# A change to a kernel

A Trainium2 kernel in raw Bass. Each change is traced through the code before it is run; then its result is given, and at the end why.

## The inputs

The reference program's inputs, by name, type and shape:

~~~text
x: float32 [6250, 128]
src: int32 [106250]
dst: int32 [106250]
edge_attr_64: float32 [106250, 64]
edge_weight: float32 [106250]
L0_gnn_We1: float32 [64, 128]
L0_gnn_be1: float32 [128]
L0_gnn_We2: float32 [128, 128]
L0_gnn_be2: float32 [128]
L0_gnn_Wt: float32 [1, 128]
L0_gnn_bt: float32 [128]
L0_gnn_Wn1: float32 [256, 128]
L0_gnn_bn1: float32 [128]
L0_gnn_Wn2: float32 [128, 128]
L0_gnn_bn2: float32 [128]
~~~

## The kernel

This version passes the check below. Parts that the changes do not touch are left out, as marked.

~~~python
from contextlib import ExitStack
import concourse.bass as bass
from concourse import mybir
ALU = mybir.AluOpType
ACT = mybir.ActivationFunctionType
AX_X = mybir.AxisListType.X
F32 = mybir.dt.float32
BF16 = mybir.dt.bfloat16
I32 = mybir.dt.int32
DVE_ENGINE = mybir.EngineType.DVE
PE_ENGINE = mybir.EngineType.PE
ACT_ENGINE = mybir.EngineType.Activation
P = 128
TILES = 4
GE = TILES * P
SG = 4
SE = SG * GE
W = 64
EPS = 1e-5
NEWTON = 3
NEWTON_START = 0x5f375a86
RSTD_STEPS = 3 + 3 * NEWTON
BT = 4
XCH = 2
RING = 4
PAIR = 2
PE2 = PAIR * GE
EF_LAG, MSG_LAG, H_LAG, SUM_LAG, ADD_LAG, SUPER_LAG = 1, 2, 3, 3, 4, 6
RAW, RAW_BEFORE = 8, 4
ORDER = [0, 2, 1, 3]
SRC_AT = 7
def gnn_kernel(nc, x, src, dst, edge_attr, edge_weight, We1, be1, We2, be2, Wt, bt, Wn1, bn1, Wn2, bn2, out):
    N, C = x.shape
    E, F = edge_attr.shape
    SUPERS = 1 + E // SE
    G = SUPERS * SG
    SHARED = SUPERS * SE - E
    PAIRS = G // PAIR
    BODY = 4
    SLOTS = PAIR * BODY
    TURNS = SUPERS // 2
    SPAN_TABLES = 4
    SUFFIX_STEPS = next(n for n in range(16) if 1 << n >= SUPERS)
    STEPS = PAIRS + SUPER_LAG - 1
    ROWS = [P, G - P]
    BN = BT * P
    FULL = N // BN
    LAST = N - FULL * BN
    BLOCKS = [(P, BT)] * FULL + [(LAST, 1)]
    CHUNKS = FULL // XCH
    JOBS = BLOCKS + [(P, BT)] * RAW_BEFORE
    ZERO = -(-(N + W) // len(BLOCKS))
    assert C == P and F == 64 and E % SE and SUPERS % 2 == 0 and P < G <= 2 * P
    assert FULL % XCH == 0 and 0 < LAST <= P and 0 < SHARED <= GE
    assert TILES * C == BT * C and BT * C == BN and RAW == 2 * SG == SLOTS and RAW_BEFORE == SG
    table = nc.dram_tensor("node_table", (N, C), F32).ap()
    spans_dram = nc.dram_tensor("spans_dram", (G, 2), I32).ap()
    with ExitStack() as ctx:
        def sb(name, shape, dt=F32):
            return ctx.enter_context(nc.sbuf_tensor(name, shape, dt))
        def psum(name, shape):
            return ctx.enter_context(nc.psum_tensor(name, shape, F32))
        def sem(name):
            return ctx.enter_context(nc.semaphore(name))
# ... lines 65 to 74 left out
        staged_own = sb("staged_own", [P, 3, BT * C])
        raw_own = sb("raw_own", [P, RAW - RAW_BEFORE, GE])
        acc = sb("acc", [P, 2, N + W])
        sums, counts = acc[:, 0, :], acc[:, 1, :]
# ... lines 79 to 83 left out
        src_e = sb("src_e", [P, G, TILES], I32)
        raw_e = sb("raw_e", [P, RAW, TILES], I32)
        dst_e = sb("dst_e", [P, G, TILES])
        dst_more = sb("dst_more", [P, TILES])
# ... lines 88 to 108 left out
        raw_rows = ([h[:, SLOTS - RAW_BEFORE + g, :] for g in range(RAW_BEFORE)]
                    + [raw_own[:, g, :] for g in range(RAW - RAW_BEFORE)])
        raw_pairs = [h[:, 4:6, :], h[:, 6:8, :], raw_own[:, 0:2, :], raw_own[:, 2:4, :]]
        xT = efw[:, :, :].rearrange("p a (b t n) -> p (a b) t n", b=2, t=BT)
# ... lines 113 to 116 left out
        psS = psum("psS", [P, 512])
        psE = psum("psE", [P, 2, GE])
        psM = psum("psM", [P, PAIR, GE])
        pair_sums = psS[:, 0:PAIR * W].rearrange("p (q w) -> p q w", q=PAIR)
        y_ps = psS[:, PAIR * W:PAIR * W + 2 * C]
        last_sums = [psS[:, 0:W], psT[:, 0:W]]
        xT_banks = [psT[:, :], psS[:, :]]
        table_banks = [psE[:, 0, :], psE[:, 1, :], psM[:, 0, :], psM[:, 1, :]]
        end_banks = [psM[:, 0, 0:C], psE[:, 1, 0:C], psH[:, 0, 0:C], psH[:, 1, 0:C]]
        ids_banks = [[psH[:, 0, :], psH[:, 1, :]], [psM[:, 0, :], psM[:, 1, :]]]
        raw_bank = psS[:, :]
        raw_xT = onehot[:, 1, :, :].rearrange("p t w -> p (t w)")
        wn1_in, weights_in, late_in, src_in, dst_in = (
            sem(n) for n in ("wn1_in", "weights_in", "late_in", "src_in", "dst_in"))
        x_in = [sem(f"x_in{i}") for i in range(CHUNKS + 1)]
        table_out = [sem(f"table_out{i}") for i in range(3)]
        span_out, spans_in = sem("span_out"), sem("spans_in")
        ea_in = [sem(f"ea_in{i}") for i in range(2)]
        ew_in = [sem(f"ew_in{i}") for i in range(2)]
        raw_e_in = [sem(f"raw_e_in{i}") for i in range(3)]
        raw_in = [sem(f"raw_in{i}") for i in range(RAW)]
        gather_in = [sem(f"gather_in{i}") for i in range(BODY)]
        last_gather_in = [sem(f"last_gather_in{i}") for i in range(1 + TILES)]
        y_out = sem("y_out")
        ident_ready, zero_ready, window_ids_ready, tables_zero = (
            sem(n) for n in ("ident_ready", "zero_ready", "window_ids_ready", "tables_zero"))
        xT_ps, xT_ready, table_ps, table_ready = (sem(n) for n in ("xT_ps", "xT_ready", "table_ps", "table_ready"))
        raw_xT_ps, raw_xT_ready, raw_ps, raw_ready = (
            sem(n) for n in ("raw_xT_ps", "raw_xT_ready", "raw_ps", "raw_ready"))
        src_cast, dst_cast, dst_moved = sem("src_cast"), sem("dst_cast"), sem("dst_moved")
        dst_shifted = sem("dst_shifted")
        src_ps, dst_ps, src_e_ready, dst_e_ready = (
            sem(n) for n in ("src_ps", "dst_ps", "src_e_ready", "dst_e_ready"))
        span_found, span_ready, spans_ready = (sem(n) for n in ("span_found", "span_ready", "spans_ready"))
        eaT_ps, eaT_ready, h1_ps, h1_ready, tw_ready = (
            sem(n) for n in ("eaT_ps", "eaT_ready", "h1_ps", "h1_ready", "tw_ready"))
        ef_ps, efw_ready, msg_ps, pre_ready, h_ready = (
            sem(n) for n in ("ef_ps", "efw_ready", "msg_ps", "pre_ready", "h_ready"))
        onehot_ready, hits_ready, last_counted = (sem(n) for n in ("onehot_ready", "hits_ready", "last_counted"))
        sum_ps, sums_ready, acc_added, y_copied = (
            sem(n) for n in ("sum_ps", "sums_ready", "acc_added", "y_copied"))
        last_pre, last_h = sem("last_pre"), sem("last_h")
        more_first, more_onehot, more_moved, more_hits, more_counted, more_sum, more_added = (
            sem(n) for n in ("more_first", "more_onehot", "more_moved", "more_hits", "more_counted", "more_sum",
                             "more_added"))
        staged, lowest_step, mean_var_ready = sem("staged"), sem("lowest_step"), sem("mean_var_ready")
        end_ps, end_y = sem("end_ps"), sem("end_y")
        mean_var = sb("mean_var", [P, BT + 1, 2])
        var, half, rstd, shift = (sb(n, [P, BT + 1]) for n in ("var", "half", "rstd", "shift"))
        bits = sb("bits", [P, BT + 1], I32)
        class Room:
            def __init__(self, name, rows, n, at, free, bank, sums, counts, y, x_at):
                self.rows, self.bank, self.sums, self.counts, self.y, self.x_at = rows, bank, sums, counts, y, x_at
                self.at = at
                self.stats = sb(f"{name}_stats", [rows, n, 6])
                self.y_ps, self.y_ready, self.stats_ready, self.moments_ready = (
                    sem(f"{name}_{what}") for what in ("y_ps", "y_ready", "stats_ready", "moments_ready"))
                self.rstd_step, self.shift_ready, self.y_done = (
                    sem(f"{name}_{what}") for what in ("rstd_step", "shift_ready", "y_done"))
                self.free = free
        def tiled(a):
            return a.rearrange("p (t c) -> p t c", c=C)
# ... lines 179 to 184 left out
        def by_block(a):
            return a[0:FULL * BN].rearrange("(b p t) c -> p b (t c)", p=P, t=BT), a[FULL * BN:N]
# ... lines 187 to 189 left out
        def wait(eng, semaphore, value):
            if not (isinstance(value, int) and value <= 0):
                eng.wait_ge(semaphore, value)
        def wait_table(eng):
            for r, n in enumerate((RING, RING, len(BLOCKS) - 2 * RING)):
                eng.wait_ge(table_out[r], 16 * n)
        def live(i, k, lag):
            return not isinstance(i, int) or 0 <= i * BODY + k - lag < PAIRS
        def upto(n):
            return min(n, PAIRS) if isinstance(n, int) else n
        def super_at(i, k):
            return i * 2 + (k - SUPER_LAG) // 2
        def super_live(i, k):
            return k % 2 == 0 and (not isinstance(i, int) or 0 <= super_at(i, k) < SUPERS)
        def super_place(k):
            return (k - SUPER_LAG) * PAIR % SLOTS
        checked = {}
        def straight_line(eng, step, finish):
            for s in range(STEPS):
                if s == BODY:
                    eng.wait_ge(spans_ready, SPAN_TABLES)
                    eng.nop(nofuse=True)
                step(s // BODY, s % BODY)
                finish(s // BODY, s % BODY)
        def main_loop(eng, engine, step, finish, end, held):
# ... lines 215 to 218 left out
            eng.wait_ge(spans_ready, SPAN_TABLES)
            eng.nop(nofuse=True)
            most = nc.values_load(widest_all[0:1, 0:1], engines=(engine,), min_val=0, max_val=N - 1)
            with eng.If(most < W):
# ... lines 223 to 245 left out
        STAGE, TILE, Y, SCALE, ROWS_AT = 0, 1, 3, 0, 1
        def count_blocks(eng, name):
            blocks = eng.alloc_register(name)
            eng.reg_mov(blocks, 0)
            return blocks
        def lowest_of(engine, i):
            return nc.values_load(lowest[0:1, bass.ds(i * 2 - 2, 1)], engines=(engine,), min_val=0, max_val=N - 1)
        def finish_one(eng, blocks, low, work, last):
            b = eng.snap(blocks, min_val=0, max_val=FULL)
            with eng.If(low - b * BN >= BN):
                work(eng.snap(blocks, min_val=0, max_val=FULL - 1))
                if last:
                    eng.reg_add(blocks, blocks, 1)
        def widest_of(engine, m):
            return nc.values_load(widest[0:1, bass.ds(m, 1)], engines=(engine,), min_val=0, max_val=N - 1)
        def span_of(engine, g):
            return (nc.values_load(spans[0:1, bass.ds(g, 1), 0], engines=(engine,), min_val=0, max_val=N - 1),
                    nc.values_load(spans[0:1, bass.ds(g, 1), 1], engines=(engine,), min_val=0, max_val=N - 1))
        def least_of(engine, g):
            return nc.values_load_multi_w_load_instructions(
                spans[0:1, bass.ds(g, PAIR), 0], engines=(engine,), min_val=0, max_val=N - 1,
                skip_runtime_bounds_check_because="the least of the group's nodes, which the inputs bound")[1]
        def by_group(a):
            return [a[E - SE:E].rearrange("(g e) -> g e", e=GE),
                    a[0:(P - SG) * GE].rearrange("(g e) -> g e", e=GE),
                    a[(P - SG) * GE:(G - SG) * GE].rearrange("(g e) -> g e", e=GE)]
# ... lines 272 to 279 left out
        N_WEIGHTS = len(loads_act) + len(loads_sp)
        @block.sync
        def _(sp):
            def load_x(c):
                sp.dma_start(x_sb[:, c * XCH:(c + 1) * XCH, :],
                             x_blocks[:, c * XCH:(c + 1) * XCH, :]).then_inc(x_in[c], 16)
            def load_rows(tile, a, landed):
                last, first, second = by_group(a)
                for to, of in ((tile[0:SG, 0, :], last), (tile[SG:P, 0, :], first), (tile[0:ROWS[1], 1, :], second)):
                    sp.dma_start(to, of).then_inc(landed, 16)
            def load_edges(slot, start):
                sp.dma_start(ea[slot][:, :, :],
                             edge_attr[bass.ds(start, SE), :].rearrange("(g p j) f -> p g (j f)", p=P, j=TILES))\
                    .then_inc(ea_in[slot], 16)
            def load_weights_of(slot, start):
                sp.dma_start(ew[slot][:, :, :].rearrange("p g e -> p (g e)"),
                             edge_weight[bass.ds(start, SE)].rearrange("(a e) -> a e", a=1).to_broadcast([P, SE]))\
                    .then_inc(ew_in[slot], 16)
            def load_raw_e(n, a, b):
                part = src[E - SE:E] if a < SG else src[0:SE]
                sp.dma_start(raw_e[:, a:b, :], part.rearrange("(g p j) -> p g j", p=P, j=TILES)
                             [:, a % SG:(b - 1) % SG + 1, :]).then_inc(raw_e_in[n], 16)
            load_raw_e(0, 0, 2)
# ... lines 303 to 313 left out
            for b, (rows, n) in enumerate(BLOCKS):
                sp.wait_ge(table_ready, b + 1)
                sp.dma_start(table_blocks[:, b, :] if b < FULL else table_last,
                             table_sb[b][0:rows, 0:n * C]).then_inc(table_out[min(b // RING, 2)], 16)
                if b == RING:
# ... lines 319 to 337 left out
        def _(pool):
            pool.memset(ident[:, :], 0.0).then_inc(ident_ready, 1)
            pool.wait_ge(ident_ready, 1)
            pool.affine_select(out=ident[:, :], in_=ident[:, :], compare_op=ALU.not_equal, fill=1.0,
                               base=0, pattern=[[-1, P]], channel_multiplier=1).then_inc(ident_ready, 1)
            pool.iota(window_ids[:, :], pattern=[[1, W]], base=0, channel_multiplier=0,
                      allow_small_or_imprecise_dtypes=True).then_inc(window_ids_ready, 1)
            pool.memset(zero_c[:, :], 0.0).then_inc(zero_ready, 1)
            def gather_rows(to, rows, index, landed):
                pool.indirect_dma_start(to, None, rows, bass.IndirectOffsetOnAxis(index, 0)).then_inc(landed, 16)
            for g in range(RAW):
                if g % 2 == 0 and g <= SG:
                    pool.wait_ge(raw_e_in[g // 2], 16)
                for t in range(TILES):
                    gather_rows(raw_rows[g][:, t * C:(t + 1) * C], x, raw_e[:, g, ORDER[t]:ORDER[t] + 1], raw_in[g])
            pool.wait_ge(src_e_ready, 2)
            wait_table(pool)
            for p in range(RAW // PAIR, PAIRS):
                if p >= RAW // PAIR + BODY:
                    pool.wait_ge(pre_ready, p - (BODY - 1))
                    pool.nop(nofuse=True)
                if p > RAW // PAIR:
                    pool.wait_ge(gather_in[(p - 1) % BODY], (p - 1) // BODY * (16 * TILES * PAIR))
                    pool.nop(nofuse=True)
                for q in range(PAIR):
                    for t in range(TILES):
                        if p < PAIRS - 1:
                            landed = gather_in[p % BODY]
                        else:
                            landed = last_gather_in[0 if q == 0 else 1 + t]
                        gather_rows(gathered[:, p % BODY * PAIR + q, t * C:(t + 1) * C], table,
                                    src_e[:, p * PAIR + q, t:t + 1], landed)
        @block.scalar
        def _(act):
            for to, of in loads_first:
                act.dma_start(to, of).then_inc(wn1_in, 16)
            for to, of in loads_act:
                act.dma_start(to, of).then_inc(weights_in, 16)
            act.wait_ge(zero_ready, 1)
            nc.scalar.activation(shift[:, 0:1], zero_c[:, :], ACT.Sigmoid).then_inc(full.y_done, 1)
            def zero_counts(b):
                at = slice(b * ZERO, min(N + W, (b + 1) * ZERO))
                nc.scalar.activation(counts[:, at], zero_c[:, :].to_broadcast([P, at.stop - at.start]), ACT.Copy)\
                    .then_inc(tables_zero, 1)
            for b, (rows, n) in enumerate(JOBS):
                act.wait_ge(xT_ps, b + 1)
                wait(act, table_ps, b - (RING - 1))
                nc.scalar.activation(xT[:, b % RING, 0:n, 0:rows],
                                     xT_banks[b % 2].rearrange("p (t n) -> p t n", t=BT)[:, 0:n, 0:rows],
# ... lines 387 to 391 left out
            def copy_sums(g, k):
                act.wait_ge(sum_ps, g + 1)
                nc.scalar.activation(found[:, k % BODY, :, 0, :], pair_sums, ACT.Copy).then_inc(sums_ready, 1)
            def copy_last_sums(q):
                act.wait_ge(sum_ps, PAIRS + q)
                nc.scalar.activation(found[:, (PAIRS - 1) % BODY, q, 0, :], last_sums[q], ACT.Copy)\
                    .then_inc(sums_ready, 1)
            def relu(at):
                return nc.scalar.activation(at, at, ACT.Relu)
            def last_step(at):
                act.wait_ge(last_pre, 1)
                relu(h[:, at, :]).then_inc(last_h, 1)
                copy_sums(PAIRS - 2, PAIRS - 2)
                for t in range(TILES):
                    act.wait_ge(last_pre, 2 + t)
                    relu(h[:, at + 1, t * C:(t + 1) * C]).then_inc(last_h, 1)
                    if t == TILES // 2 - 1:
                        copy_last_sums(0)
                copy_last_sums(1)
            def copy_raw(n):
                act.wait_ge(raw_xT_ps, n + 1)
                nc.scalar.activation(raw_xT, raw_bank, ACT.Copy).then_inc(raw_xT_ready, 1)
            def step(i, k):
                s = i * BODY + k
                if s >= PAIRS + 2:
                    if s == PAIRS + 2:
                        last_step((PAIRS - 1) % BODY * PAIR)
                    return
                if live(i, k, ADD_LAG):
                    copy_sums(s - ADD_LAG, k - ADD_LAG)
                if TILE < k <= TILE + BT // 2 and 1 <= i < TURNS:
                    if k == TILE + 1:
                        low["now"] = lowest_of(ACT_ENGINE, i)
                    finish_one(act, blocks, low["now"], lambda b: copy_tiles((k - TILE - 1) * 2), False)
                if live(i, k, H_LAG):
                    g = s - H_LAG
                    at = g % BODY * PAIR
                    act.wait_ge(pre_ready, g + 1)
                    relu(h[:, at:at + PAIR, :].rearrange("p q e -> p (q e)")).then_inc(h_ready, 1)
                if live(i, k, 0):
                    act.wait_ge(eaT_ps, s + 1)
                    nc.scalar.activation(eaT[:, k % 2, :], psT[:, :], ACT.Copy).then_inc(eaT_ready, 1)
                if s < RAW - RAW_BEFORE - 1:
                    copy_raw(s)
                if s == 0:
                    act.wait_ge(table_out[0], 16 * RING)
                    relu_h1(s)
                if s == 1:
                    act.wait_ge(table_out[1], 16 * RING)
                if live(i, k, 0):
                    if s < BODY:
                        for n in ([], [0], [1], [2, 3])[s]:
                            weigh(n)
                    else:
                        weigh(s)
                    if s:
                        relu_h1(s)
                if s == RAW - RAW_BEFORE - 2:
                    copy_raw(s + 1)
            def weigh(s):
                if s % 2 == 0:
                    act.wait_ge(ew_in[s // 2 % 2], s // BODY * 16 + 16)
                wait(act, efw_ready, s - 1)
                nc.scalar.activation(
                    tw[:, s % 2, :].rearrange("c (o i m) -> c o i m", o=2, i=2),
                    ew[s // 2 % 2][:, s % 2 * PAIR:(s % 2 + 1) * PAIR, :]
                    .rearrange("c q (p i o) -> c o i (q p)", i=2, o=2),
                    ACT.Sigmoid, bias=bt_c[:, :], scale=wt_c[:, :]).then_inc(tw_ready, 1)
            def relu_h1(s):
                act.wait_ge(h1_ps, s + 1)
                nc.scalar.activation(h1[:, s % 2, :], psH[:, :, :].rearrange("p r e -> p (r e)"), ACT.Relu,
                                     bias=be1_c[:, :]).then_inc(h1_ready, 1)
            def copy_tiles(t):
                nc.scalar.activation(y_rows[:, t:t + 2, :].rearrange("p t c -> p (t c)"), y_ps, ACT.Copy)\
                    .then_inc(y_copied, 1)
            def make_rows(room, b, tiles):
                act.wait_ge(room.shift_ready, b + 1)
                act.nop(nofuse=True)
                for t in tiles:
                    nc.scalar.activation(room.x_at(b, t, 1).rearrange("p a c -> p (a c)"), room.y[:, t, :],
                                         ACT.Identity, bias=shift[:, t:t + 1], scale=rstd[:, t:t + 1])\
                        .then_inc(room.y_done, 1)
            def make_block(b):
                make_rows(full, b, range(BT))
                store_block(b)
            def store_block(b):
                act.wait_ge(full.y_done, b * BT + (BT + full.free))
                act.dma_start(out_blocks[:, bass.ds(b, 1), :], x_sb[:, bass.ds(b, 1), :]).then_inc(y_out, 16)
            def finish(i, k):
                if k == ROWS_AT and 2 <= i <= TURNS:
                    finish_one(act, blocks, low["now"], make_block, True)
# ... lines 483 to 494 left out
        def _(pe):
            def transpose_ids(a, b):
                rows = ids_f[0:ROWS[b], a, b, :].rearrange("g (p j) -> g j p", j=TILES)
                for q, j in enumerate(ORDER):
                    mm = nc.tensor.transpose(ids_banks[a][b][:, q * P:q * P + ROWS[b]], rows[:, j, :],
                                             ident[0:ROWS[b], 0:ROWS[b]])
                mm.then_inc((src_ps, dst_ps)[a], 1)
            def transpose_x(b):
                rows, n = JOBS[b]
                if b >= len(BLOCKS):
                    pe.wait_ge(raw_in[b - len(BLOCKS)], 16 * TILES)
                elif b % XCH == 0:
                    pe.wait_ge(x_in[b // XCH], 16)
                wait(pe, xT_ready, b - 1)
                of = x_sb[0:rows, b, :] if b < len(BLOCKS) else raw_rows[b - len(BLOCKS)]
                for q in range(n):
                    mm = nc.tensor.transpose(xT_banks[b % 2][:, q * P:q * P + rows],
                                             of[:, q * C:(q + 1) * C], ident[0:rows, 0:rows])
                mm.then_inc(xT_ps, 1)
            def multiply_x(b):
                rows, n = JOBS[b]
                pe.wait_ge(xT_ready, b + 1)
                wait(pe, table_ready, b - 3)
                for q in range(n):
                    mm = nc.tensor.matmul(table_banks[b % 4][0:rows, q * P:(q + 1) * P], xT[:, b % RING, q, 0:rows],
                                          wn1[:, 0, :], start=True, stop=True)
                mm.then_inc(table_ps, 1)
# ... lines 522 to 541 left out
            def more_windows(m, s, k, wide):
                with pe.If(wide >= W):
                    wait(pe, efw_ready, upto(s - EF_LAG))
                    if isinstance(m, int) and m == SUPERS - 1:
                        pe.wait_ge(last_h, 1 + TILES)
                    else:
                        pe.wait_ge(h_ready, s - (SUPER_LAG - 2))
                    for q in range(SG):
# ... lines 550 to 561 left out
            def multiply_tile(rows, room, at, bank):
                nc.tensor.matmul(bank, room.sums[:, at], wn2[:, :], start=True, stop=False)
                return nc.tensor.matmul(bank, room.counts[:, at], bn2_all[:, :], start=False, stop=True)
            def node_tiles(b, t):
                if t == 0:
                    pe.wait_ge(staged, b * 2 + 2)
                    pe.nop(nofuse=True)
                for q in range(2):
                    mm = multiply_tile(P, full, slice((t + q) * P, (t + q + 1) * P), y_ps[:, q * C:(q + 1) * C])
                if t + 2 == BT:
                    mm.then_inc(full.y_ps, 1)
            def add_up(to, k, q, t):
                return nc.tensor.matmul(to, h[:, (k - SUM_LAG) % BODY * PAIR + q, t * C:(t + 1) * C],
                                        onehot[:, (k - SUM_LAG) % 2, q * TILES + t, :],
                                        start=(t == 0), stop=(t == TILES - 1))
            def step(i, k):
                s = i * BODY + k
                if checked[PE_ENGINE] and super_live(i, k):
                    more_windows(super_at(i, k), s, k, widest_of(PE_ENGINE, super_at(i, k)))
                raw = isinstance(i, int) and i == 0
                if k == TILE and not (isinstance(i, int) and not 1 <= i < TURNS):
                    low["now"] = lowest_of(PE_ENGINE, i)
                if raw and k == 3:
# ... lines 585 to 597 left out
                if raw and k == 0:
                    pe.wait_ge(dst_moved, 2)
                    pe.wait_ge(table_ready, len(JOBS) - 1)
                    for r in range(2):
                        transpose_ids(1, r)
                late_sums = isinstance(i, int) and s in (SUM_LAG, PAIRS + 1)
                if not late_sums:
                    sums_step(i, k, s)
                if live(i, k, MSG_LAG):
                    g = s - MSG_LAG
                    if isinstance(i, int) and g == PAIRS - 1:
                        pe.wait_ge(pre_ready, PAIRS - 1)
                    if raw and k == MSG_LAG:
                        pe.wait_ge(dst_e_ready, 2)
                    pe.wait_ge(efw_ready, g + 1)
                    for q in range(PAIR):
                        for t in range(TILES):
                            of = slice((t * PAIR + q) * P, (t * PAIR + q + 1) * P)
                            mm = nc.tensor.matmul(psM[:, q, t * P:(t + 1) * P], efw[:, (k - MSG_LAG) % 2, of],
                                                  wn1[:, 1, :], start=True, stop=True)
                    mm.then_inc(msg_ps, 1)
                if raw and k == SUM_LAG:
                    pe.wait_ge(raw_ready, RAW - RAW_BEFORE)
                if late_sums:
                    sums_step(i, k, s)
                if live(i, k, 0):
                    pe.wait_ge(eaT_ready, s + 1)
                    if raw and k == 0:
                        pe.wait_ge(src_e_ready, 2)
                    for a in range(2):
                        mm = nc.tensor.matmul(psH[:, a, :], we1[a * F:(a + 1) * F, :],
                                              eaT[a * F:(a + 1) * F, k % 2, :], start=True, stop=True)
                    mm.then_inc(h1_ps, 1)
                if raw and k in (0, 2):
                    raw_product(k)
                if live(i, k, EF_LAG):
                    if raw and k == EF_LAG:
                        pe.wait_ge(table_ready, len(JOBS))
                        pe.wait_ge(h1_ready, 1)
                    if isinstance(i, int) and s - EF_LAG == PAIRS - 1:
                        pe.wait_ge(h1_ready, PAIRS)
                    for r in range(2):
                        mm = nc.tensor.matmul(psE[:, r, :], we2[:, :], h1[:, (k - EF_LAG) % 2, r * GE:(r + 1) * GE],
                                              start=True, stop=True)
                    mm.then_inc(ef_ps, 1)
                if raw and k == 1:
                    raw_product(1)
                if raw and k == 2:
                    raw_transposes(3)
            def sums_step(i, k, s):
                if live(i, k, SUM_LAG) and not (isinstance(i, int) and s - SUM_LAG == PAIRS - 1):
                    pe.wait_ge(h_ready, s - SUM_LAG + 1)
                if TILE <= k < TILE + BT // 2 and not (isinstance(i, int) and not 1 <= i < TURNS):
                    finish_one(pe, blocks, low["now"], lambda b: node_tiles(b, (k - TILE) * 2), k > TILE)
                if live(i, k, SUM_LAG):
                    g = s - SUM_LAG
                    if isinstance(i, int) and g == PAIRS - 1:
                        sum_last(k)
                    else:
                        for q in range(PAIR):
                            for t in range(TILES):
                                mm = add_up(pair_sums[:, q, :], k, q, t)
                        mm.then_inc(sum_ps, 1)
            def sum_last(k):
                pe.wait_ge(sums_ready, PAIRS - 1)
                for q in range(PAIR):
                    for t in range(TILES):
                        pe.wait_ge(last_h, 1 if q == 0 else 2 + t)
                        mm = add_up(last_sums[q], k, q, t)
                    mm.then_inc(sum_ps, 1)
                    if q == 0 and not checked[PE_ENGINE]:
                        multiply_counts()
            def multiply_counts():
                pe.wait_ge(last_counted, 2 * PAIR)
                nc.tensor.matmul(last.bank[0:LAST, 0:C], counts[:, FULL * BN:N], bn2_all[:, :], start=True, stop=False)
                b = pe.snap(blocks, min_val=0, max_val=FULL)
                with pe.If(b < FULL):
                    b = pe.snap(blocks, min_val=0, max_val=FULL - 1)
                    pe.wait_ge(staged, b * 2 + 1)
                    pe.nop(nofuse=True)
                    for t in range(BT):
                        nc.tensor.matmul(end_banks[t], staged_counts[:, t * P:(t + 1) * P], bn2_all[:, :],
                                         start=True, stop=False)
            def raw_transposes(n):
                pe.wait_ge(raw_in[RAW_BEFORE + n], 16 * TILES)
                wait(pe, raw_ready, n)
                for q in range(TILES):
                    mm = nc.tensor.transpose(raw_bank[:, q * P:(q + 1) * P],
                                             raw_rows[RAW_BEFORE + n][:, q * C:(q + 1) * C], ident[:, :])
                mm.then_inc(raw_xT_ps, 1)
            def raw_product(n):
                pe.wait_ge(raw_xT_ready, n + 1)
                for q in range(TILES):
                    mm = nc.tensor.matmul(raw_bank[:, q * P:(q + 1) * P], raw_xT[:, q * P:(q + 1) * P],
                                          wn1[:, 0, :], start=True, stop=True)
                mm.then_inc(raw_ps, 1)
            def finish(i, k):
                pass
            def finish_all(b):
                pe.wait_ge(staged, b * 2 + 2)
                pe.nop(nofuse=True)
                for q in range(BT):
                    at = slice(q * P, (q + 1) * P)
                    mm = multiply_tile(P, full, at, full.bank[:, at])
                mm.then_inc(full.y_ps, 1)
            def end():
# ... lines 704 to 710 left out
                with pe.If(b < FULL):
                    b = pe.snap(blocks, min_val=0, max_val=FULL - 1)
                    pe.wait_ge(staged, b * 2 + 2)
                    pe.nop(nofuse=True)
                    for t in range(BT):
                        nc.tensor.matmul(end_banks[t], staged_sums[:, t * P:(t + 1) * P], wn2[:, :],
                                         start=False, stop=True).then_inc(end_ps if t < BT - 1 else full.y_ps, 1)
                    with pe.If(b < FULL - 1):
                        with pe.Fori(b + 1, FULL) as b:
# ... lines 720 to 723 left out
        def _(dve):
            def cast(a, rows, b, done):
                nc.vector.tensor_copy(ids_f[0:ROWS[b], a, b, :], rows[0:ROWS[b], b, :]).then_inc(done, 1)
            def spread(ids, a, b, ready):
                nc.vector.tensor_copy(ids[:, b * P:b * P + ROWS[b], :].rearrange("p g q -> p q g"),
                                      ids_banks[a][b].rearrange("p (q g) -> p q g", q=TILES)[:, :, 0:ROWS[b]])\
                    .then_inc(ready, 1)
            def find_spans(b):
                for n, op in enumerate((ALU.min, ALU.max)):
                    nc.vector.tensor_reduce(span_f[0:ROWS[b], b, n:n + 1], ids_f[0:ROWS[b], 1, b, :], AX_X, op)\
                        .then_inc(span_found, 1)
            def move_ids(b):
                nc.vector.tensor_scalar(ids_f[0:ROWS[b], 1, b, :], ids_f[0:ROWS[b], 1, b, :],
                                        span_f[0:ROWS[b], b, 0:1], None, ALU.subtract).then_inc(dst_shifted, 1)
            def add_bias(to, bank):
                rows, n = to.shape[0], to.shape[1] // C
                return nc.vector.tensor_tensor(
                    tiled(to), tiled(bank[0:rows, 0:n * C]),
                    bn1_all[0:rows, :].rearrange("p (a c) -> p a c", a=1).to_broadcast([rows, n, C]), ALU.add)
            def add_bias_of(b):
                rows, n = JOBS[b]
                dve.wait_ge(table_ps, b + 1)
                add_bias(table_sb[b][0:rows, 0:n * C] if b < len(BLOCKS) else raw_rows[b - len(BLOCKS)],
                         table_banks[b % 4]).then_inc(table_ready, 1)
            def find_lowest():
# ... lines 749 to 802 left out
            def dst_of(g):
                return dst_e[:, bass.ds(g, 1), :].rearrange("p a t -> p (a t)")
            def find_hits(to, dst_at):
                tiles = to.shape[1]
                return nc.vector.tensor_tensor(
                    to, window_ids[:, :].rearrange("p (a w) -> p a w", a=1).to_broadcast([P, tiles, W]),
                    dst_at.rearrange("p (t a) -> p t a", a=1).to_broadcast([P, tiles, W]), ALU.is_equal)
            def add_tiles(to, hot):
                return nc.vector.tensor_reduce(to, hot.rearrange("p t w -> p w t"), AX_X, ALU.add)
            def add_at(to, lo, what):
                at = to[:, bass.ds(lo, W)]
                return nc.vector.tensor_tensor(at, at, what, ALU.add)
            def add_found(lo, place, q):
                at = acc[:, :, bass.ds(lo, W)]
                return nc.vector.tensor_tensor(at, at, found[:, place, q, :, :], ALU.add)
            def more_windows(m, s, wide):
                with dve.If(wide >= W):
                    dve.wait_ge(acc_added, upto(s - ADD_LAG) * PAIR)
                    if isinstance(s, int) and s > PAIRS + 1:
                        dve.wait_ge(last_counted, 2 * PAIR)
                    for q in range(SG):
                        lo, hi = span_of(DVE_ENGINE, m * SG + q)
                        with dve.If(hi - lo >= W):
# ... lines 826 to 828 left out
                            dve.wait_ge(more_first, dve.snap(wide_groups, min_val=1))
                            dve.nop(nofuse=True)
                            with dve.Fori(lo + W, hi + 1, W) as at:
                                dve.reg_add(windows, windows, 1)
# ... lines 833 to 846 left out
            def make_pre(to, of, rows):
                return nc.vector.tensor_tensor(to, of, rows, ALU.add)
            def hot(g, k, q):
                find_hits(onehot[:, (k - MSG_LAG) % 2, q * TILES:(q + 1) * TILES, :],
                          dst_e[:, bass.ds(g * PAIR + q, 1), :].rearrange("p a t -> p (a t)")).then_inc(onehot_ready, 1)
            def hits(g, k):
                dve.wait_ge(onehot_ready, (g + 1) * PAIR)
                nc.vector.tensor_reduce(
                    found[:, (k - MSG_LAG) % BODY, :, 1, :],
                    onehot[:, (k - MSG_LAG) % 2, :, :].rearrange("p (q t) w -> p q w t", q=PAIR), AX_X, ALU.add)\
                    .then_inc(hits_ready, 1)
            def second_layer(g, k):
                dve.wait_ge(ef_ps, g + 1)
                nc.vector.scalar_tensor_tensor(efw[:, (k - EF_LAG) % 2, :],
                                               psE[:, :, :].rearrange("p r e -> p (r e)"), be2_c[:, :],
                                               tw[:, (k - EF_LAG) % 2, :], ALU.add, ALU.mult)\
                    .then_inc(efw_ready, 1)
            def pre(g, i, k):
                place = (k - MSG_LAG) % BODY
                at = slice(place * PAIR, (place + 1) * PAIR)
                dve.wait_ge(msg_ps, g + 1)
                if isinstance(g, int) and g < RAW // PAIR:
                    rows = raw_pairs[g]
                    if g < RAW_BEFORE // PAIR:
                        dve.wait_ge(table_ready, len(BLOCKS) + (g + 1) * PAIR)
                    else:
                        dve.wait_ge(raw_ready, (g + 1) * PAIR - RAW_BEFORE)
                else:
                    rows = gathered[:, at, :]
                    dve.wait_ge(gather_in[place], (i - 1 if k < MSG_LAG else i) * (16 * TILES * PAIR))
                make_pre(h[:, at, :], psM[:, :, :], rows).then_inc(pre_ready, 1)
            def step(i, k):
                s = i * BODY + k
                if isinstance(i, int) and s == RAW - RAW_BEFORE - 1:
                    add_raw_bias(s)
                if checked[DVE_ENGINE] and super_live(i, k):
                    more_windows(super_at(i, k), s, widest_of(DVE_ENGINE, super_at(i, k)))
                    if isinstance(i, int) and super_at(i, k) == SUPERS - 1:
                        stage_first_counts()
                if isinstance(i, int) and s > PAIRS:
                    last_step(s)
                    return
                if live(i, k, ADD_LAG):
                    g = s - ADD_LAG
                    lows = ahead.pop(k) if k in ahead else least_of(DVE_ENGINE, g * PAIR)
                    dve.wait_ge(sums_ready, g + 1)
                    wait(dve, acc_added, g * PAIR)
                    add_found(lows[0], (k - ADD_LAG) % BODY, 0).then_inc(acc_added, 1)
                if live(i, k, MSG_LAG):
                    g = s - MSG_LAG
                    if isinstance(g, int) and g == 0:
                        dve.wait_ge(dst_e_ready, 2)
                    hot(g, k, 0)
                if live(i, k, ADD_LAG):
                    g = s - ADD_LAG
                    dve.wait_ge(acc_added, g * PAIR + 1)
                    add_found(lows[1], (k - ADD_LAG) % BODY, 1).then_inc(acc_added, 1)
                if live(i, k, MSG_LAG):
                    hot(s - MSG_LAG, k, 1)
                    hits(s - MSG_LAG, k)
                if isinstance(i, int) and s == PAIRS:
                    dve.wait_ge(sum_ps, PAIRS - 2)
                    for q in range(PAIR):
                        hot(PAIRS - 1, k + 1, q)
                    hits(PAIRS - 1, k + 1)
                    second_layer(PAIRS - 1, k)
                    pre(PAIRS - 2, i, k)
                    return
                if isinstance(i, int) and s == 0:
                    for r in range(2):
                        dve.wait_ge(dst_ps, 1 + r)
                        spread(dst_e, 1, r, dst_e_ready)
                    add_raw_bias(0)
                if live(i, k, MSG_LAG):
                    pre(s - MSG_LAG, i, k)
                if isinstance(i, int) and s == 2:
                    add_raw_bias(2)
                if live(i, k, EF_LAG):
                    if isinstance(i, int) and s < ADD_LAG:
                        dve.wait_ge(tw_ready, s - EF_LAG + 1)
                    second_layer(s - EF_LAG, k)
                if isinstance(i, int) and s == 1:
                    add_raw_bias(1)
                    find_lowest()
                if k < BODY - 1 and live(i, k + 1, ADD_LAG):
                    ahead[k + 1] = least_of(DVE_ENGINE, (s + 1 - ADD_LAG) * PAIR)
            last_lows = {}
            def last_step(s):
                at = (PAIRS - 1) % BODY * PAIR
                if s == PAIRS + 1:
# ... lines 937 to 945 left out
                    for n in range(2 * PAIR):
                        if n == 0:
                            dve.wait_ge(acc_added, (g + 1) * PAIR)
                        else:
                            dve.wait_ge(last_counted, n)
                        g, q = PAIRS - 2 + n // PAIR, n % PAIR
# ... lines 952 to 967 left out
            def add_sums(g, q):
                dve.wait_ge(sums_ready, g + 1 if g < PAIRS - 1 else g + 1 + q)
                dve.wait_ge(acc_added, g * PAIR + q)
                add_at(sums, last_lows[g][q], found[:, g % BODY, q, 0, :]).then_inc(acc_added, 1)
            def pre_tile(at, t):
                of = slice(t * C, (t + 1) * C)
                dve.wait_ge(last_gather_in[1 + t], 16)
                make_pre(h[:, at, of], psM[:, 1, of], gathered[:, at, of]).then_inc(last_pre, 1)
            def add_raw_bias(n):
                dve.wait_ge(raw_ps, n + 1)
                add_bias(raw_rows[RAW_BEFORE + n], raw_bank).then_inc(raw_ready, 1)
            blocks = count_blocks(dve, "dve_blocks")
            def stage_one(b, to, of):
                nc.vector.tensor_copy(to.rearrange("c (t p) -> c t p", t=BT),
                                      of[:, bass.ds(b * BN, BN)].rearrange("c (p t) -> c t p", t=BT))\
                    .then_inc(staged, 1)
            def stage(b):
                stage_one(b, staged_counts, counts)
                stage_one(b, staged_sums, sums)
            def stage_first_counts():
                b = dve.snap(blocks, min_val=0, max_val=FULL)
                with dve.If(b < FULL):
                    dve.wait_ge(last_counted, 2 * PAIR)
                    dve.nop(nofuse=True)
                    stage_one(dve.snap(blocks, min_val=0, max_val=FULL - 1), staged_counts, counts)
            def make_y(room, b, n, product):
                nc.vector.scalar_tensor_tensor(room.y, room.x_at(b, 0, n), 2.0, product,
                                               ALU.mult, ALU.add).then_inc(room.y_ready, 1)
                dve.wait_ge(room.y_ready, b + 1)
                dve.nop(nofuse=True)
                for t in range(n):
                    nc.vector.bn_stats(room.stats[:, t, :], room.y[:, t, :]).then_inc(room.stats_ready, 1)
            def moments(room, b, n):
                dve.wait_ge(room.stats_ready, b * n + n)
                dve.nop(nofuse=True)
                for t in range(n):
                    nc.vector.bn_aggr(mean_var[0:room.rows, room.at, :][:, t, :], room.stats[:, t, :])\
                        .then_inc(room.moments_ready, 1)
                dve.wait_ge(room.moments_ready, b * n + n)
            def start_scale(room, b, at):
                nc.vector.tensor_scalar(var[0:room.rows, at], mean_var[0:room.rows, at, 1], EPS, None, ALU.add)\
                    .then_inc(room.rstd_step, 1)
                dve.wait_ge(room.rstd_step, b * RSTD_STEPS + 1)
                nc.vector.tensor_scalar(bits[0:room.rows, at], var[0:room.rows, at].bitcast(I32), 1, None,
                                        ALU.logical_shift_right).then_inc(room.rstd_step, 1)
                dve.wait_ge(room.rstd_step, b * RSTD_STEPS + 2)
                nc.vector.tensor_scalar(rstd[0:room.rows, at].bitcast(I32), bits[0:room.rows, at], -1.0,
                                        float(NEWTON_START), ALU.mult, ALU.add).then_inc(room.rstd_step, 1)
            def newton(room, b, at, n):
                before = b * RSTD_STEPS + (3 + 3 * n)
                to, own, x = half[0:room.rows, at], rstd[0:room.rows, at], var[0:room.rows, at]
                dve.wait_ge(room.rstd_step, before)
                nc.vector.tensor_tensor(to, own, x, ALU.mult).then_inc(room.rstd_step, 1)
                dve.wait_ge(room.rstd_step, before + 1)
                nc.vector.scalar_tensor_tensor(to, to, -0.5, own, ALU.mult, ALU.mult).then_inc(room.rstd_step, 1)
                dve.wait_ge(room.rstd_step, before + 2)
                nc.vector.scalar_tensor_tensor(own, to, 1.5, own, ALU.add, ALU.mult).then_inc(room.rstd_step, 1)
            def find_shift(room, b, at):
                dve.wait_ge(room.rstd_step, b * RSTD_STEPS + RSTD_STEPS)
                nc.vector.scalar_tensor_tensor(shift[0:room.rows, at], mean_var[0:room.rows, at, 0], -1.0,
                                               rstd[0:room.rows, at], ALU.mult, ALU.mult).then_inc(room.shift_ready, 1)
            def scale(room, b, at):
                start_scale(room, b, at)
                for m in range(NEWTON):
                    newton(room, b, at, m)
                find_shift(room, b, at)
            def make_row(room, b, t):
                nc.vector.tensor_scalar(room.x_at(b, t, 1), room.y[:, t:t + 1, :],
                                        rstd[0:room.rows, room.at][:, t:t + 1], shift[0:room.rows, room.at][:, t:t + 1],
                                        ALU.mult, ALU.add).then_inc(room.y_done, 1)
            def block_y(b):
                dve.wait_ge(y_copied, b * 2 + 2)
                dve.nop(nofuse=True)
                make_y(full, b, BT, y_rows)
            def block_scale(b):
                moments(full, b, BT)
                scale(full, b, full.at)
            low = {}
            def finish(i, k):
                if k == SCALE and not (isinstance(i, int) and not 2 <= i <= TURNS):
                    finish_one(dve, blocks, lowest_of(DVE_ENGINE, i - 1), block_scale, True)
                if k == STAGE and not (isinstance(i, int) and not 1 <= i < TURNS):
                    wait(dve, acc_added, i * SLOTS - SLOTS)
                    low["now"] = lowest_of(DVE_ENGINE, i)
                    finish_one(dve, blocks, low["now"], stage, False)
                if k == Y and not (isinstance(i, int) and not 1 <= i < TURNS):
                    finish_one(dve, blocks, low["now"], block_y, False)
            def y_of(b):
                dve.wait_ge(full.y_ps, b + 1)
                dve.nop(nofuse=True)
                make_y(full, b, BT, tiled(full.bank[:, :]))
            def end_tile(b, t):
                return nc.vector.scalar_tensor_tensor(full.y[:, t:t + 1, :], full.x_at(b, t, 1), 2.0,
                                                      tiled(end_banks[t]), ALU.mult, ALU.add)
            def last_y():
                dve.wait_ge(last.y_ps, 1)
                make_y(last, 0, 1, tiled(last.bank[0:LAST, 0:C]))
                moments(last, 0, 1)
            def finish_all(b):
                stage(b)
                y_of(b)
                moments(full, b, BT)
                scale(full, b, full.at)
# ... lines 1071 to 1110 left out
_INS = ['x', 'src', 'dst', 'edge_attr_64', 'edge_weight', 'L0_gnn_We1', 'L0_gnn_be1', 'L0_gnn_We2', 'L0_gnn_be2',
        'L0_gnn_Wt', 'L0_gnn_bt', 'L0_gnn_Wn1', 'L0_gnn_bn1', 'L0_gnn_Wn2', 'L0_gnn_bn2']
_OUT = ((6250, 128), 'float32')
def kernel(**inputs):
# ... lines 1115 to 1120 left out
    for name in _INS:
        a = _np.ascontiguousarray(inputs[name])
        arrays[f"in_{name}"] = a
        args.append(nc.dram_tensor(f"in_{name}", a.shape, _mybir.dt.from_np(a.dtype), kind="ExternalInput").ap())
    shape, dtype = _OUT
    args.append(nc.dram_tensor("out_y", shape, _mybir.dt.from_np(_np.dtype(dtype)), kind="ExternalOutput").ap())
# ... lines 1127 to 1130 left out
~~~

## The check

Each version is built for the chip and then run in the instruction-level simulator with its race detector on. The run must end, and the outputs must be finite and agree with the reference within bounds. A version can fail by a data race, a semaphore race, a deadlock, NaN or inf, wrong values, a read of memory that it has not written, or a refusal by the build. The simulator fills memory that was never written with NaN and refuses most reads of bytes that still belong to an earlier tile. The race detector takes semaphore waits and drains, with what follows from them, as order. Queue order serves between TensorE's matmuls and transposes, except in the row-tile case below; on another engine it does not order a compute instruction's write after an earlier compute instruction's read, whatever the distance. It also counts as data races, when nothing orders them, two engines on one PSUM bank and 32-partition quadrant, reads included; two matmuls from different row tiles of one tiling mode into one bank and quadrant; and two Pool instructions in which different Q7 cores both read or both write the same 16 partitions, the cores being counted from each operand's start partition. A wait on an engine's compute instruction covers its earlier compute instructions. Most reads of SBUF or PSUM bytes last written under another tensor's name are refused, padding included.

## Change 1, to the kernel above

~~~diff
--- before.py
+++ after.py
@@ -356,9 +356,6 @@
                 if p >= RAW // PAIR + BODY:
                     pool.wait_ge(pre_ready, p - (BODY - 1))
                     pool.nop(nofuse=True)
-                if p > RAW // PAIR:
-                    pool.wait_ge(gather_in[(p - 1) % BODY], (p - 1) // BODY * (16 * TILES * PAIR))
-                    pool.nop(nofuse=True)
                 for q in range(PAIR):
                     for t in range(TILES):
                         if p < PAIRS - 1:
@@ -621,6 +618,7 @@
                 if late_sums:
                     sums_step(i, k, s)
                 if live(i, k, 0):
+                    follow_gathers(s, 5)
                     pe.wait_ge(eaT_ready, s + 1)
                     if raw and k == 0:
                         pe.wait_ge(src_e_ready, 2)
@@ -636,6 +634,7 @@
                         pe.wait_ge(h1_ready, 1)
                     if isinstance(i, int) and s - EF_LAG == PAIRS - 1:
                         pe.wait_ge(h1_ready, PAIRS)
+                    follow_gathers(s, 8)
                     for r in range(2):
                         mm = nc.tensor.matmul(psE[:, r, :], we2[:, :], h1[:, (k - EF_LAG) % 2, r * GE:(r + 1) * GE],
                                               start=True, stop=True)
@@ -678,6 +677,10 @@
                     for t in range(BT):
                         nc.tensor.matmul(end_banks[t], staged_counts[:, t * P:(t + 1) * P], bn2_all[:, :],
                                          start=True, stop=False)
+            def follow_gathers(s, tiles):
+                p = s - MSG_LAG
+                if isinstance(p, int) and RAW // PAIR <= p < PAIRS - 1:
+                    pe.wait_ge(gather_in[p % BODY], (p // BODY - 1) * (16 * TILES * PAIR) + 16 * tiles)
             def raw_transposes(n):
                 pe.wait_ge(raw_in[RAW_BEFORE + n], 16 * TILES)
                 wait(pe, raw_ready, n)
~~~

### Trace

1. The hunks in order.
   - Hunk 1 (Pool): drops, for every p > 4, the wait on `gather_in[(p - 1) % BODY]` for `(p - 1) // BODY * 128` and its nop.
   - Hunk 2 (PE, `live(i, k, 0)`): adds `follow_gathers(s, 5)` before the `eaT_ready` wait.
   - Hunk 3 (PE, `EF_LAG` block): adds `follow_gathers(s, 8)` before the psE matmuls.
   - Hunk 4: defines the helper. With p = s - 2 a Python int and 4 <= p < PAIRS - 1, PE waits `gather_in[p % 4]` for `(p // 4 - 1) * 128 + 16 * tiles`. No buffer, bank or shape changes.

2. Hunk 1, slot reuse. Could a gather overwrite a `gathered` slot still being read? Pair 8 writes slots 0 and 1, last used by pair 4. `pool.wait_ge(pre_ready, p - (BODY - 1))` asks for 5, so the pre of pair 4 has completed. Pair 9 asks for 6, which is pair 5. The surviving wait closes the reuse.

3. Hunk 1, who still waits for the data? Pair 4's pre is at i=1, k=2 and waits `gather_in[0]` for 1*128. Pair 6's is at i=2, k=0 and waits `gather_in[2]` for (2-1)*128. Each is the full count of eight gathers at 16. Pair PAIRS-1 has its own `last_gather_in`. DVE's view is complete without the Pool wait. Up to four pairs, 32 indirect DMAs, may now be in flight instead of at most two pairs.

4. Are DVE's own waits still unambiguous? Pairs 4 to 7 use semaphores 0 to 3. Pair 8 returns to semaphore 0 only after `pre_ready` 5, and that pre came after DVE's wait for 128. Increments 129 and up are ordered behind that wait. The old waits are sound.

5. Hunk 4 by hand, where s is an int. At s=5, p=3: nothing. At s=6, p=4: semaphore 0, first call 80, second call 128. At s=7, p=5: semaphore 1, 80 then 128. At s=10, p=8: semaphore 0, 128+80=208 then 256. The last is p = PAIRS-2 at s = PAIRS; there `live(i, k, 0)` is false, while EF_LAG's block runs and waits for the full count. Where s is a register value in the loop, the helper adds nothing. How `main_loop` splits its trips is left out.

6. Can the new waits block for ever? PE at s waits for pair s-2. Pool issues that pair after the pre of pair s-6, whose message product PE issued at step s-4. The message product of pair s-2 is issued earlier in this same step. No cycle appears.

7. What satisfies the value 80? Pair 4's eight gathers (q in 0..1, t in 0..3) all carry `.then_inc(landed, 16)` on `gather_in[0]`, issued back to back with no wait between them. The Trainium skill's DMA page says a DMA's increments come from up to 16 SDMA engines that finish independently. Nothing orders DMAs across the engines, and two in flight on one semaphore can fill one another's count. So 80 can be reached by the first five gathers, or by portions of all eight. Different sets of increments meet this wait, with a total of 128 pending. Issue on one Pool queue does not settle it.

8. Does it matter that PE reads no gathered bytes? For the data, no: `we1`, `eaT` and psH have their own waits. The semaphore test concerns the wait itself, and the check names a wait that different increments can meet. The kernel's own tile-by-tile use at the end gives each tile a separate `last_gather_in[1 + t]`; these new waits lack that separation.

9. Are later increments ordered behind PE's waits? DVE's `pre(4)` needs `msg_ps` 5, which PE signals before `follow_gathers(6, 5)`, plus `gather_in[0]` 128. It then raises `pre_ready` to 5, and Pool may issue pair 8, incrementing semaphore 0 while PE is still ahead of its wait for 80. The wait for 128 in the next block sits no earlier. Nothing from PE's waits leads to pair 8's issue, so even the full-count call has later increments not ordered with it.

10. Weighing: slot reuse, DVE's data waits and progress hold. The fault met first is in the added PE waits: at s=6, 80 of 128 on `gather_in[0]` from eight unordered DMAs, followed by the unordered pair 8 increments. It follows from the program's structure rather than one unlucky timing. The forecast is a semaphore race report, with no data race or wrong value before it.

Verdict before the run: it fails with a semaphore race (chance of passing: 7 in 100).

### Result

The version failed with a semaphore race.

~~~text
SemaphoreRace: PE (I-7035) waits for semaphore $132 gather_in0 >= 80, which can be met by Pool (I-424) (incremented it to 16), Pool (I-427) (incremented it to 32), Pool (I-430) (incremented it to 48), Pool (I-433) (incremented it to 64), Pool (I-436) (incremented it to 80) and also by Pool (I-433) (incremented it to 64), Pool (I-436) (incremented it to 80), Pool (I-439) (incremented it to 96), Pool (I-442) (incremented it to 112), Pool (I-445) (incremented it to 128): on hardware the wait may pass after either.
~~~

## Trying a fix

Step 7 found it. `follow_gathers(s, 5)` at s=6, p=4 makes `gather_in0` >= 80, while pair 4's eight unordered gathers raise it to 128, so the listed sets I-424 to I-436 and I-433 to I-445 both meet it. The repair must count all eight gathers.

~~~diff
--- before.py
+++ after.py
@@ -619,5 +619,5 @@
                     sums_step(i, k, s)
                 if live(i, k, 0):
-                    follow_gathers(s, 5)
+                    follow_gathers(s, 8)
                     pe.wait_ge(eaT_ready, s + 1)
                     if raw and k == 0:
~~~

Pair 4 now needs 128, all its increments, and later pairs likewise end on a multiple of 128. Pair 8 is issued after `pre_ready` 5, whose pre waited for the same 128, so its increments are ordered after the counted ones. PE's earlier full wait adds a progress risk, but Pool needs only the pre of pair s-6, and pair s-2's message product is already issued. Left-out aliases of `gathered`, with Pool's wait gone, remain the main doubt. Chance of passing: 88 in 100.

The patched version passed the check.

The run confirms that the full count of pair 4 cures the race; the patched version was not run on a chip. It adds more order than needed: PE now waits for all eight gathers before the psH products, so the point after five is given up. The try was too strict in "must count all eight gathers": a semaphore of their own for the first five, waited for in full, would also leave the wait no other set to meet it. In steps that run both calls, the second repeats the first; at s = PAIRS it still acts alone. The pass bears out no aliasing doubt of the forecast, which rested on left-out lines. The removal of Pool's wait was not tested alone.

## Why change 1 failed

The deciding rule is in the Trainium skill's DMA page: DMAs in flight finish independently and can fill one another's count on a shared semaphore. Before the change the printed code of PE had no wait on `gather_in`. Pool's and DVE's waits on it asked for every increment issued on it so far, so no other set could meet them.

On a chip the early passage is real by that page, but the printed code shows no harm: PE reads no gathered row, its operands have their own waits, and DVE waited for the full 128 before reading `gathered`. The wait only paces PE. Not run on a chip.

The trace in hindsight. Step 7 decided it.

Step 3 is false in "instead of at most two pairs": the removed wait made pair 5 wait `gather_in[0]` for 128, all of pair 4, so one pair of eight gathers was in flight.

Step 9 is false as a fault in "even the full-count call has later increments not ordered with it". An increment that a wait does not count is safe when it is ordered after the increments that the wait counted. Pool issues pair 8 after `pre_ready` 5, hence after DVE's wait for all of pair 4, as step 4 had said. Step 10 repeats the error in "followed by the unordered pair 8 increments". The patched version keeps that order of events, waits for the full count twice and passes.

Step 5 left the unprinted `main_loop` split open; the fault at s=6 does not need it.

To carry over. When a change adds a wait for part of a group of DMAs, check whether an increment that the wait does not count is ordered neither after the wait nor after the increments that it counts. If one is, wait for the whole group, give the part its own semaphore and wait for that in full, or order every such increment after the increments that the wait counts, even when the wait only paces an engine.
